# A change to a kernel

A Trainium2 kernel in raw Bass. Each change is traced through the code before it is run; then its result is given, and at the end why.

## The inputs

From the reference program:

~~~python
kernel_name = 'mk_adj_ffn_d1_adj_r2_925aa3'
_drawn_inputs = setup_inputs
def setup_inputs(seed: int=0):
    np.random.seed(seed)
    _w = jnp.asarray
    def _rec_inputs():
        import jax
        import jax.numpy as jnp
        _gk = jax.random.key(seed)
        x = -0.0003929 + 0.9999 * jax.random.normal(jax.random.fold_in(_gk, 1), (64, 128, 256), jnp.float32)
        _a = jax.random.bernoulli(jax.random.fold_in(_gk, 2), 0.0625, (128, 128))
        _a = jnp.logical_or(_a, jnp.swapaxes(_a, -1, -2))
        _a = jnp.logical_or(_a, jnp.eye(128, dtype=bool))
        _af = _a.astype(jnp.float32)
        _af = _af * jax.random.uniform(jax.random.fold_in(_gk, 3), (128, 128), jnp.float32, 0.05, 1)
        adj = _af
        return (x, adj)
    x, adj = _rec_inputs()
    def _L0_gnn_setup():
        import jax, jax.numpy as jnp
        import numpy as np
        B, N, F_IN, F_OUT = (16, 1024, 256, 256)
        key = jax.random.key(seed)
        k1, k2, k3 = jax.random.split(key, 3)
        x = jax.random.normal(k1, (B, N, F_IN), dtype=jnp.float32)
        adj = jax.random.uniform(k2, (N, N), dtype=jnp.float32)
        bound = np.sqrt(6.0 / F_OUT)
        weight = jax.random.uniform(k3, (F_IN, F_OUT), dtype=jnp.float32, minval=-bound, maxval=bound)
        bias = jnp.zeros((F_OUT,), dtype=jnp.float32)
        return {'x': x, 'adj': adj, 'weight': weight, 'bias': bias}
    _L0_gnn_all = _L0_gnn_setup()
    _L0_gnn_in = {k: v for k, v in _L0_gnn_all.items() if k in ('weight', 'bias')}
    del _L0_gnn_all
    def _L0_ffn_setup():
        import jax, jax.numpy as jnp
        import numpy as np
        D_MODEL = 256
        NUM_EXPERTS = 8
        TOP_K = 2
        FFN_MULT = 2
        HIDDEN = FFN_MULT * D_MODEL
        BATCH, SEQ = (4, 1024)
        key = jax.random.key(seed)
        k_x, k_g, k_bg, k_w1, k_w3, k_w2 = jax.random.split(key, 6)
        sd = 1.0 / np.sqrt(D_MODEL).astype(np.float32)
        sh = 1.0 / np.sqrt(HIDDEN).astype(np.float32)
        return {'x': jax.random.normal(k_x, (BATCH, SEQ, D_MODEL), dtype=jnp.float32), 'Wg': jax.random.normal(k_g, (D_MODEL, NUM_EXPERTS), dtype=jnp.float32) * sd, 'bg': jax.random.normal(k_bg, (NUM_EXPERTS,), dtype=jnp.float32) * 0.01, 'W1': jax.random.normal(k_w1, (NUM_EXPERTS, D_MODEL, HIDDEN), dtype=jnp.float32) * sd, 'W3': jax.random.normal(k_w3, (NUM_EXPERTS, D_MODEL, HIDDEN), dtype=jnp.float32) * sd, 'W2': jax.random.normal(k_w2, (NUM_EXPERTS, HIDDEN, D_MODEL), dtype=jnp.float32) * sh}
    _L0_ffn_all = _L0_ffn_setup()
    _L0_ffn_in = {k: v for k, v in _L0_ffn_all.items() if k in ('Wg', 'bg', 'W1', 'W3', 'W2')}
    del _L0_ffn_all
    return {'x': x, 'adj': adj, 'L0_gnn_weight': _L0_gnn_in['weight'], 'L0_gnn_bias': _L0_gnn_in['bias'], 'L0_ffn_Wg': _L0_ffn_in['Wg'], 'L0_ffn_bg': _L0_ffn_in['bg'], 'L0_ffn_W1': _L0_ffn_in['W1'], 'L0_ffn_W3': _L0_ffn_in['W3'], 'L0_ffn_W2': _L0_ffn_in['W2']}
def setup_inputs(seed=0):
    import zlib
    import numpy as np
    out = dict(_drawn_inputs(seed))
    spreads = {'L0_gnn_bias': (0.0, 0.1)}
    factors = {}
    for name, (base, spread) in spreads.items():
        noise = np.random.default_rng([zlib.crc32(name.encode()), seed]).standard_normal(out[name].shape)
        drawn = base * np.exp(spread * noise) if base else spread * noise
        out[name] = jnp.asarray(drawn.astype(out[name].dtype))
    for name, factor in factors.items():
        out[name] = (out[name] * factor).astype(out[name].dtype)
    return out
~~~

## The kernel

This version passes the check below. Parts that the changes do not touch are left out, as marked.

~~~python
from contextlib import ExitStack
import concourse.bass as bass
from concourse import mybir
ALU = mybir.AluOpType
ACT = mybir.ActivationFunctionType
F32 = mybir.dt.float32
F16 = mybir.dt.float16
BF16 = mybir.dt.bfloat16
I32 = mybir.dt.int32
U32 = mybir.dt.uint32
AX_X = mybir.AxisListType.X
MAX_OVER_PARTITIONS = bass.bass_isa.ReduceOp.max
P = 128
EPS = 1e-5
class Steps:
    def __init__(self, engine, semaphore):
        self.engine, self.semaphore, self.at, self.done = engine, semaphore, 0, 0
    def mark(self, instruction):
        instruction.then_inc(self.semaphore, 1)
        self.done += 1
    def wait(self):
        self.engine.wait_ge(self.semaphore, self.at + self.done)
# ... lines 23 to 27 left out
def build(nc, x, adj, gnn_w, gnn_b, wg, bg, w1, w3, w2, out):
    B, N, D = x.shape
    E, _, HID = w1.shape
    T = B * N
    TOP = 2
    assert N == P and D == 2 * P and HID == 4 * P and T % (4 * P) == 0
    KC = D // P
    HC = HID // P
    G = 4
    NG = T // (G * P)
    TILE = 2 * P
    NT = T * TOP // TILE + E - 1
    NTP = NT + 1
    REGION = T + TILE
    ROW = D + 8
    TOKEN, MARGIN, FIRST = D, D + 1, D + 2
    PIECE = KC * HID
    SLOT = 3 * PIECE
    PER_GROUP = G * P * TOP // TILE
    LEAD = 8
    ROUTED = LEAD - 1
    EARLY = ROUTED * PER_GROUP - (E - 1)
    PER_STEP = 3
    SQUARES, CUTS = 4, 4
    PAIR = 2
    FIRST_CUT = SQUARES + 1
    assert HC * D == PIECE and PAIR * SQUARES == E and PAIR * CUTS == E and FIRST_CUT + CUTS == LEAD + 1
    INTERLEAVED = PER_STEP * (NG - 2 - LEAD)
    assert (NG - LEAD) % 2 == 0 and INTERLEAVED < EARLY and (NT - EARLY) % 2 == 0
    X_SCALE = 2.0 ** 11
    DVE_LINKS = {"cut": 36, "tiles": 36}
    ROUTER = 4
    DOWN = (5, 7)
    TURN = 6
    SUM = 7
    tokens_in = x.rearrange("b n d -> (b n) d")
    routed = nc.dram_tensor("routed", (E * REGION + TILE, ROW), F32).ap()
    with ExitStack() as ctx:
        def sb(name, shape, dt):
            return ctx.enter_context(nc.sbuf_tensor(name, shape, dt))
        def sem(name):
            return ctx.enter_context(nc.semaphore(name))
        bank = [ctx.enter_context(nc.psum_tensor(f"bank{i}", [P, 512], F32)) for i in range(8)]
        ident32 = sb("ident32", [P, P], F32)
        ident16 = sb("ident16", [P, P], F16)
        before = sb("before", [P, P], BF16)
# ... lines 74 to 91 left out
        squares = shared[:, :].bitcast(BF16).rearrange("p (k w) -> p k w", k=PAIR)
        assert PAIR * SLOT == 6 * HC * TILE
        norm = sb("norm", [P, 4], F32)
# ... lines 95 to 181 left out
        std1_ready = sem("std1_ready")
        norm1_ready = sem("norm1_ready")
# ... lines 184 to 188 left out
        stats2_ready = sem("stats2_ready")
        std2_ready = sem("std2_ready")
        norm2_ready = sem("norm2_ready")
# ... lines 192 to 204 left out
        norm_ready = sem("norm_ready")
        root_ready = sem("root_ready")
# ... lines 207 to 209 left out
        w_low = sem("w_low")
        counts_ready = sem("counts_ready")
        pad_at_ready = sem("pad_at_ready")
        tiles_ready = sem("tiles_ready")
# ... lines 214 to 229 left out
        def phase1_steps(engine, step, between, steps=None):
            def pairs(n0, n1, kind):
                base = steps.at + steps.done if steps is not None else 0
                with engine.Fori(0, (n1 - n0) // 2) as i:
                    for k in range(2):
                        if steps is not None:
                            steps.restart(i * (2 * DVE_LINKS[kind]) + (base + k * DVE_LINKS[kind]))
                        step(i * 2 + (n0 + k), (n0 + k) % 2, kind)
                        assert steps is None or steps.done == DVE_LINKS[kind], (kind, steps.done)
                if steps is not None:
                    steps.restart(base + (n1 - n0) * DVE_LINKS[kind])
            for n in range(SQUARES):
                step(n, n % 2, "squares")
            step(SQUARES, SQUARES % 2, "scales")
            pairs(FIRST_CUT, LEAD + 1, "cut")
            between()
            step(LEAD + 1, (LEAD + 1) % 2, "tiles")
            pairs(LEAD + 2, NG - 2, "tiles")
            step(NG - 2, (NG - 2) % 2, "tiles")
            step(NG - 1, (NG - 1) % 2, "last")
            step(NG, NG % 2, "end")
        def early(n, par, k):
            return (n - (LEAD + 1)) * PER_STEP + k, ((par - (LEAD + 1)) * PER_STEP + k) % 2
        def tiles_after(engine, tile, after_first, late=lambda: None):
            for i in range(INTERLEAVED, EARLY):
                tile(i, i % 2)
                if i == INTERLEAVED:
                    after_first()
            late()
            with engine.Fori(0, (NT - EARLY) // 2 - 1) as i:
                for k in range(2):
                    tile(i * 2 + (EARLY + k), (EARLY + k) % 2)
            tile(NT - 2, (NT - 2) % 2)
            tile(NT - 1, (NT - 1) % 2)
        def is_first(n, k=1):
            return isinstance(n, int) and n < k
# ... lines 266 to 294 left out
            def step(n, par, kind):
                if kind == "squares":
                    load_weights(n)
                if kind != "end":
                    sp.wait_ge(h1_done, (n + 1) * G)
                    sp.dma_start(out[bass.ds(n * (G * P), G * P), :].rearrange("(t p) d -> p t d", p=P),
                                 h1[:, par, :, :]).then_inc(h1_stored[par], 16)
                    if not (isinstance(n, int) and n + 2 >= NG):
                        sp.dma_start(xg[:, par, :, :], tokens_in[bass.ds((n + 2) * (G * P), G * P), :].rearrange(
                            "(t p) d -> p t d", p=P)).then_inc(x_loaded[par], 16)
                if kind == "tiles":
                    for k in range(PER_STEP):
                        i, tile_par = early(n, par, k)
                        load_tile(i + 2, tile_par)
# ... lines 309 to 331 left out
        def _(pool):
# ... lines 333 to 362 left out
            def low_parts(n, par):
                for t in range(G):
                    pool.wait_ge(high_ready, n * G + t + 1)
                    nc.gpsimd.tensor_tensor(rows16[:, par, t, D:2 * D], xn2[:, par, t, :], rows16[:, par, t, 0:D],
                                            ALU.subtract).then_inc(low_ready, 1)
# ... lines 368 to 376 left out
            def add(i, par):
                pool.wait_ge(y_ready, i + 1)
                if not is_first(i):
                    pool.wait_ge(y_added, i * 32)
                pool.sem_inc(pool_passed)
                for c in range(2):
                    pool.indirect_dma_start(
                        out, bass.IndirectOffsetOnAxis(ap=target[:, par, c:c + 1], axis=0),
                        y[:, par, c, :], None, compute_op=ALU.add).then_inc(y_added, 16)
            def step(n, par, kind):
                if kind == "tiles":
                    low_parts(n - 1, 1 - par)
                    if is_first(n, LEAD + 2):
                        scatter(n - 2, par)
                    else:
                        i, tile_par = early(n, par, 0)
                        add(i - 1, 1 - tile_par)
                    add(*early(n, par, 0))
                    scatter(n - 1, 1 - par)
                    add(*early(n, par, 1))
                    return
                if kind == "last":
                    low_parts(n - 1, 1 - par)
                    scatter(n - 1, 1 - par)
                    return
                if kind == "end":
                    low_parts(n - 1, 1 - par)
                    add(INTERLEAVED - 1, (INTERLEAVED - 1) % 2)
                    scatter(n - 1, 1 - par)
                    return
                if not is_first(n):
                    low_parts(n - 1, 1 - par)
                if not is_first(n, 2):
                    scatter(n - 2, par)
            def stored(groups):
                pool.wait_ge(dump_stored, 16)
                for par in range(2):
                    pool.wait_ge(h1_stored[par], 16 * groups // 2)
            phase1_steps(pool, step, lambda: stored(LEAD))
            tiles_after(pool, add, lambda: None, lambda: stored(NG))
            pool.wait_ge(y_added, NT * 32)
        @block.scalar
        def _(act):
            act.wait_ge(degree_sum, 1)
            nc.scalar.activation(degree[:, 2:3], degree[:, 1:2], ACT.Sqrt).then_inc(degree_root, 1)
            def root(n, which, ready, done):
                act.wait_ge(ready, n + 1)
                nc.scalar.activation(std[:, which, :], mean_var[:, which, :, 1], ACT.Sqrt).then_inc(done, 1)
            def normalise1(n, par):
                act.wait_ge(norm1_ready, n + 1)
                for t in range(G):
                    nc.scalar.activation(xn[:, par, t, :], xg[:, par, t, :], ACT.Identity,
                                         bias=shift[:, 0, t:t + 1], scale=inv_std[:, 0, t:t + 1]
                                         ).then_inc(xn_ready, 1)
            def turn_x(i, par):
                act.wait_ge(x_turned, i + 1)
                nc.scalar.copy(xt[:, par, :, :, :].rearrange("p a c s -> p (a c s)"),
                               bank[TURN][:, :].bitcast(F16)).then_inc(xt_ready, 1)
            def tile(i, par, turn_next=True):
                def high(hc):
                    act.wait_ge(hid_ready, i * HC + hc + 1)
                    nc.scalar.copy(hh[:, par, 0, hc, :], hid[:, hc, :]).then_inc(hid_high, 1)
                if not is_first(i, 2):
                    act.wait_ge(down_ready, i - 1)
                for hc in range(HC):
                    act.wait_ge(up_ready, i * HC + hc + 1)
                    if not (is_first(i) and hc < 2):
                        act.wait_ge(hid_ready, i * HC + hc - 1)
                    nc.scalar.activation(silu[:, hc % 2, :], bank[hc][:, 0:TILE], ACT.Silu,
                                         scale=silu_scale[:, 0:1]).then_inc(silu_ready, 1)
                    if hc >= 1:
                        high(hc - 1)
                high(HC - 1)
                if turn_next and not (isinstance(i, int) and i == NT - 1):
                    turn_x(i + 1, 1 - par)
                act.wait_ge(margin_ready, i + 1)
                nc.scalar.activation(tanh[:, par, :], margin[:, par, :], ACT.Tanh, scale=0.5).then_inc(tanh_ready, 1)
            def take_z(n, t):
                act.wait_ge(z_ready, n * G + t + 1)
                if not (is_first(n) and t < 2):
                    act.wait_ge(gnn_ready, n * G + t - 1)
                nc.scalar.copy(zt[:, t % 2, :], bank[t % 2][:, 0:D]).then_inc(zt_ready, 1)
            def take_xn2(n, t):
                act.wait_ge(turned2, n * G + t + 1)
                if not (is_first(n) and t < 2):
                    act.wait_ge(logits_ready, n * G + t - 1)
                nc.scalar.copy(xn2t[:, t % 2, :], bank[t % 2][:, 0:D]).then_inc(xn2t_ready, 1)
            def normalise2(n, par):
                act.wait_ge(norm2_ready, n + 1)
                if not is_first(n, 2):
                    act.wait_ge(low_ready, (n - 1) * G)
                for t in range(G):
                    nc.scalar.activation(xn2[:, par, t, :], h1[:, par, t, :], ACT.Identity,
                                         bias=shift[:, 1, t:t + 1], scale=inv_std[:, 1, t:t + 1]
                                         ).then_inc(xn2_ready, 1)
            def high_parts(n, par, tiles):
                if not is_first(n, 2):
                    act.wait_ge(scattered[par], (n - par) * (8 * TOP * G))
                for t in tiles:
                    act.wait_ge(xn2_ready, n * G + t + 1)
                    nc.scalar.copy(rows16[:, par, t, 0:D], xn2[:, par, t, :]).then_inc(high_ready, 1)
            def square_weights(n, pieces):
                act.wait_ge(w_loaded[n], 48 * PAIR)
                if n >= 1:
                    act.wait_ge(squares_summed, n)
                for k, j in pieces:
                    at = (n * PAIR + k + 1) * SLOT + j * PIECE
                    nc.scalar.activation(squares[:, k, j * PIECE:(j + 1) * PIECE], weights[:, at:at + PIECE],
                                         ACT.Square).then_inc(squares_act, 1)
            def cut_weights(n, pieces):
                for piece in pieces:
                    e, j = (n - FIRST_CUT) * PAIR + piece // 3, piece % 3
                    act.wait_ge(w_low, e * 3 + (j + 1))
                    nc.scalar.activation(halves[:, bass.ds(e * (2 * SLOT) + j * 2 * PIECE, PIECE)],
                                         weights[:, bass.ds((e + 1) * SLOT + j * PIECE, PIECE)],
                                         ACT.Identity, scale=w_scale[:, 0:1]).then_inc(w_high, 1)
            root(0, 0, stats1_ready, std1_ready)
            act.wait_ge(x_loaded[0], 16)
            normalise1(0, 0)
            def lead_step(n, par, kind):
                def cut(*pieces):
                    if kind == "cut":
                        cut_weights(n, pieces)
                def square(*pieces):
                    if kind == "squares":
                        square_weights(n, pieces)
                take_z(n, 0)
                take_z(n, 1)
                root(n + 1, 0, stats1_ready, std1_ready)
                if not is_first(n):
                    high_parts(n - 1, 1 - par, range(0, 2))
                take_z(n, 2)
                cut(0)
                take_z(n, 3)
                if not is_first(n):
                    high_parts(n - 1, 1 - par, range(2, G))
                cut(1)
                square((0, 0))
                normalise1(n + 1, 1 - par)
                if not is_first(n):
                    take_xn2(n - 1, 0)
                    take_xn2(n - 1, 1)
                root(n, 1, stats2_ready, std2_ready)
                square((0, 1))
                if not is_first(n):
                    take_xn2(n - 1, 2)
                    take_xn2(n - 1, 3)
                cut(2, 3)
                normalise2(n, par)
                square((1, 0), (1, 1))
                if kind == "scales":
                    act.wait_ge(norm_ready, 1)
                    nc.scalar.activation(norm[:, 2:3], norm[:, 1:2], ACT.Sqrt).then_inc(root_ready, 1)
                cut(4, 5)
            def step(n, par, kind):
                more = not (isinstance(n, int) and n >= NG - 1)
                if kind == "last":
                    for t in range(G):
                        take_xn2(n - 1, t)
                    for t in range(G):
                        take_z(n, t)
                    root(n, 1, stats2_ready, std2_ready)
                    normalise2(n, par)
                    high_parts(n, par, range(G))
                    return
                if kind == "end":
                    take_xn2(n - 1, 0)
                    take_xn2(n - 1, 1)
                    turn_x(INTERLEAVED, INTERLEAVED % 2)
                    take_xn2(n - 1, 2)
                    take_xn2(n - 1, 3)
                    return
                if kind != "tiles":
                    lead_step(n, par, kind)
                    return
                for t in range(G):
                    take_z(n, t)
                if kind == "tiles":
                    turn_x(*early(n, par, 0))
                if more:
                    root(n + 1, 0, stats1_ready, std1_ready)
                root(n, 1, stats2_ready, std2_ready)
                if kind == "tiles":
                    tile(*early(n, par, 0), False)
                if not is_first(n):
                    take_xn2(n - 1, 0)
                    take_xn2(n - 1, 1)
                    if kind == "tiles":
                        turn_x(*early(n, par, 1))
                    take_xn2(n - 1, 2)
                    take_xn2(n - 1, 3)
                if kind == "tiles":
                    normalise2(n, par)
                    tile(*early(n, par, 1))
                    if more:
                        normalise1(n + 1, 1 - par)
                    high_parts(n, par, range(G))
                    tile(*early(n, par, 2), False)
            phase1_steps(act, step, lambda: high_parts(LEAD, LEAD % 2, range(G)))
            tiles_after(act, tile, lambda: None)
        @block.vector
        def _(dve):
# ... lines 579 to 581 left out
            link(nc.vector.tensor_reduce(degree[:, 0:1], adj_sb[:, :], AX_X, ALU.add))
            nc.vector.tensor_scalar(degree[:, 1:2], degree[:, 0:1], 2.0 ** -126, None, ALU.max).then_inc(degree_sum, 1)
            mark(nc.vector.tensor_scalar(degree[:, 0:1], degree[:, 0:1], 0.0, None, ALU.is_gt))
            dve.wait_ge(degree_root, 1)
# ... lines 586 to 606 left out
            def statistics1(n, par):
                dve.wait_ge(x_loaded[par], ((n - par) * 8) + 16)
                for t in range(G):
                    mark(nc.vector.bn_stats(stats[:, 0, t, :], xg[:, par, t, :]))
                steps.wait()
                dve.sem_inc(dve_passed)
                stats_of(xg, 0, stats1_ready)
            def inverse(n, which, std_ready, ready, scale):
                dve.wait_ge(std_ready, n + 1)
                link(nc.vector.reciprocal(inv_std[:, which, :], std[:, which, :]))
                if scale != 1.0:
                    link(nc.vector.tensor_scalar(inv_std[:, which, :], inv_std[:, which, :], scale, None, ALU.mult))
                nc.vector.scalar_tensor_tensor(shift[:, which, :], mean_var[:, which, :, 0], -1.0,
                                               inv_std[:, which, :], ALU.mult, ALU.mult).then_inc(ready, 1)
            def residual(n, par, tiles=range(G)):
                if not is_first(n, 2):
                    dve.wait_ge(h1_stored[par], (n - par) * 8)
                for t in tiles:
                    dve.wait_ge(gnn_ready, n * G + t + 1)
                    nc.vector.tensor_tensor(h1[:, par, t, :], bank[2 + t % 2][:, 0:D], xg[:, par, t, :], ALU.add
                                            ).then_inc(h1_done, 1)
                    if t >= 1:
                        dve.wait_ge(h1_done, n * G + t)
                        mark(nc.vector.bn_stats(stats[:, 1, t - 1, :], h1[:, par, t - 1, :]))
                if G - 1 not in tiles:
                    return
                dve.wait_ge(h1_done, n * G + G)
                mark(nc.vector.bn_stats(stats[:, 1, G - 1, :], h1[:, par, G - 1, :]))
                steps.wait()
                dve.sem_inc(dve_passed)
                stats_of(h1, 1, stats2_ready)
# ... lines 638 to 672 left out
            def places(n, par):
                dve.wait_ge(before_ready, n + 1)
                link(nc.vector.tensor_tensor(place[:, :, :], bank[ROUTER][:, 0:G * E].rearrange("p (t e) -> p t e", t=G),
                                             region_of[:, :].unsqueeze(1).to_broadcast([P, G, E]), ALU.add))
                for k in range(TOP):
                    mark(nc.vector.tensor_tensor(place_of[:, k, :, :], onehot[:, k, :, :], place[:, :, :], ALU.mult))
                steps.wait()
                link(nc.vector.tensor_reduce(slot_of[:, :, :], place_of[:, :, :, :], AX_X, ALU.add))
                nc.vector.tensor_copy(slot_index[:, par, :, :], slot_of[:, :, :]).then_inc(places_ready, 1)
# ... lines 682 to 760 left out
            def tile(i, par, turn_next=True):
                def low(hc):
                    dve.wait_ge(hid_high, i * HC + hc + 1)
                    nc.vector.tensor_tensor(hh[:, par, 1, hc, :], hid[:, hc, :], hh[:, par, 0, hc, :],
                                            ALU.subtract).then_inc(hid_low, 1)
                for hc in range(HC):
                    dve.wait_ge(silu_ready, i * HC + hc + 1)
                    if not is_first(i):
                        dve.wait_ge(hid_low, (i - 1) * HC + hc + 1)
                    nc.vector.scalar_tensor_tensor(hid[:, hc, :], bank[hc][:, TILE:2 * TILE], up_scale[:, 0:1],
                                                   silu[:, hc % 2, :], ALU.mult, ALU.mult).then_inc(hid_ready, 1)
                    if hc >= 1:
                        low(hc - 1)
                low(HC - 1)
                read_meta(i, par)
                if not is_first(i):
                    scale_y(i - 1, 1 - par)
                dve.wait_ge(tanh_ready, i + 1)
                nc.vector.tensor_scalar(gate[:, par, :], tanh[:, par, :], 1.0, y_scale[:, 0:1], ALU.add, ALU.mult
                                        ).then_inc(gate_ready, 1)
            def scale_y(i, par):
                dve.wait_ge(gate_ready, i + 1)
                dve.wait_ge(down_ready, i + 1)
                for c in range(2):
                    last = nc.vector.tensor_scalar(y[:, par, c, :], bank[DOWN[par]][:, c * D:(c + 1) * D],
                                                   gate[:, par, c:c + 1], None, ALU.mult)
                last.then_inc(y_ready, 1)
            dve.wait_ge(consts_ready, 1)
            statistics1(0, 0)
            inverse(0, 0, std1_ready, norm1_ready, 1.0)
            def lead_step(n, par, kind):
                def low(*pieces):
                    if kind == "cut":
                        low_weights(n, pieces)
                def square(k):
                    if kind != "squares":
                        return
                    dve.wait_ge(w_loaded[n], 48 * PAIR)
                    if n >= 1:
                        dve.wait_ge(squares_summed, n)
                    piece = weights[:, (n * PAIR + k + 2) * SLOT - PIECE:(n * PAIR + k + 2) * SLOT]
                    nc.vector.tensor_tensor(squares[:, k, SLOT - PIECE:SLOT], piece, piece, ALU.mult
                                            ).then_inc(squares_dve, 1)
                statistics1(n + 1, 1 - par)
                if not is_first(n, 2):
                    route(n - 2, par)
                inverse(n + 1, 0, std1_ready, norm1_ready, 1.0)
                residual(n, par, range(0, 2))
                if not is_first(n, 2):
                    places(n - 2, par)
                low(0)
                square(0)
                residual(n, par, range(2, G))
                inverse(n, 1, std2_ready, norm2_ready, X_SCALE)
                square(1)
                low(1, 2, 3, 4, 5)
                if kind == "scales":
                    dve.wait_ge(squares_summed, SQUARES)
                    nc.vector.tensor_reduce(norm[:, 0:1], bank[SUM][:, :], AX_X, ALU.max).then_inc(sum_taken, 1)
                    dve.wait_ge(sum_taken, 1)
                    nc.vector.tensor_scalar(norm[:, 1:2], norm[:, 0:1], 1.05, 2.0 ** -60, ALU.mult, ALU.max
                                            ).then_inc(norm_ready, 1)
                    scales()
            def step(n, par, kind):
                if kind == "last":
                    route(n - 1, 1 - par)
                    residual(n, par, range(0, 2))
                    places(n - 1, 1 - par)
                    residual(n, par, range(2, G))
                    inverse(n, 1, std2_ready, norm2_ready, X_SCALE)
                    return
                if kind == "end":
                    route(n - 1, 1 - par)
                    return
                if kind != "tiles":
                    lead_step(n, par, kind)
                    return
                residual(n, par, range(0, 2))
                statistics1(n + 1, 1 - par)
                if is_first(n, LEAD + 2):
                    places(n - 2, par)
                residual(n, par, range(2, G))
                tile(*early(n, par, 0))
                inverse(n + 1, 0, std1_ready, norm1_ready, 1.0)
                inverse(n, 1, std2_ready, norm2_ready, X_SCALE)
                route(n - 1, 1 - par)
                tile(*early(n, par, 1))
                places(n - 1, 1 - par)
                tile(*early(n, par, 2))
            def table_and_route():
                early_table()
                route(LEAD - 1, (LEAD - 1) % 2)
# ... lines 853 to 859 left out
        def _(pe):
# ... lines 861 to 865 left out
            def z(n, par, t):
                pe.wait_ge(xn_ready, n * G + t + 1)
                for c in range(KC):
                    mm = nc.tensor.matmul(bank[t % 2][:, c * P:(c + 1) * P], xn[:, par, t, c * P:(c + 1) * P],
                                          adj_t[:, :], start=True, stop=True)
                mm.then_inc(z_ready, 1)
            def gnn(n, t):
                pe.wait_ge(zt_ready, n * G + t + 1)
                if not (is_first(n) and t < 2):
                    pe.wait_ge(h1_done, n * G + t - 1)
                o = bank[2 + t % 2][:, 0:D]
                nc.tensor.matmul(o, ones[0:3, :], bias3[:, :], start=True, stop=False)
                for c in range(KC):
                    mm = nc.tensor.matmul(o, zt[:, t % 2, c * P:(c + 1) * P], gw_sb[:, c, :],
                                          start=False, stop=(c == KC - 1))
                mm.then_inc(gnn_ready, 1)
            def turn2(n, par, t):
                pe.wait_ge(xn2_ready, n * G + t + 1)
                for c in range(KC):
                    mm = nc.tensor.transpose(bank[t % 2][:, c * P:(c + 1) * P],
                                             xn2[:, par, t, c * P:(c + 1) * P], ident32[:, :])
                mm.then_inc(turned2, 1)
# ... lines 888 to 895 left out
            def picks_before(n, par):
                pe.wait_ge(picks_ready, n + 1)
                o = bank[ROUTER]
                nc.tensor.matmul(o[:, 0:G * E], before[:, :], picks[:, :, :].rearrange("p t e -> p (t e)"),
                                 start=True, stop=False)
                for t in range(G - 1):
                    nc.tensor.matmul(o[:, (t + 1) * E:G * E], ones[:, :],
                                     picks[:, t, :].unsqueeze(1).to_broadcast([P, G - 1 - t, E]),
                                     start=False, stop=False)
                nc.tensor.matmul(o[:, 0:G * E], ones[:, :], running[:, par, :].unsqueeze(1).to_broadcast([P, G, E]),
                                 start=False, stop=True).then_inc(before_ready, 1)
            def sum_squares(n):
                for k in range(PAIR):
                    pe.wait_ge(squares_act, (n * PAIR + k + 1) * 2)
                    pe.wait_ge(squares_dve, n * PAIR + k + 1)
                    for j in range(SLOT // 512):
                        mm = nc.tensor.matmul(bank[SUM][:, :], ones[:, :], squares[:, k, j * 512:(j + 1) * 512],
                                              start=(n == 0 and k == 0 and j == 0),
                                              stop=(n == SQUARES - 1 and k == PAIR - 1 and j == SLOT // 512 - 1))
                mm.then_inc(squares_summed, 1)
            def counts(groups, in_bank):
                pe.wait_ge(running_ready, groups)
                pe.wait_ge(places_ready, groups)
                nc.tensor.matmul(bank[in_bank][:, 0:E], ones[:, :], running[:, groups % 2, :], start=True, stop=True
                                 ).then_inc(counts_ready, 1)
            def turn_x(i, par):
                pe.wait_ge(rows_loaded[par], (i - par) * 8 + 16)
                if not is_first(i):
                    pe.wait_ge(xt_ready, i)
                o = bank[TURN][:, :].bitcast(F16)
                for c in range(2):
                    for part in range(2):
                        for k in range(KC):
                            at = (part * KC + k) * TILE + c * P
                            mm = nc.tensor.transpose(o[:, at:at + P],
                                                     xr16[:, par, c, part * D + k * P:part * D + (k + 1) * P],
                                                     ident16[:, :])
                mm.then_inc(x_turned, 1)
# ... lines 934 to 946 left out
            def tile(i, par, turn_next=True, h1_taken=None):
                w = pe.value_load(tile_weights[0:1, bass.ds(i, 1)], min_val=0, max_val=(E - 1) * 2 * SLOT)
                pe.wait_ge(xt_ready, i + 1)
                for hc in range(HC):
                    if not is_first(i):
                        pe.wait_ge(hid_ready, (i - 1) * HC + hc + 1)
                    if hc == 2 and h1_taken is not None:
                        pe.wait_ge(h1_done, h1_taken)
                    for side in range(2):
                        terms = [(k, a, b) for k in range(KC) for a, b in ((0, 0), (0, 1), (1, 0))]
                        for j, (k, a, b) in enumerate(terms):
                            mm = nc.tensor.matmul(
                                bank[hc][:, side * TILE:(side + 1) * TILE],
                                halves[:, bass.ds(w + ((2 * side + a) * PIECE + k * HID + hc * P), P)],
                                xt[:, par, b, k, :], start=(j == 0), stop=(j == len(terms) - 1))
                    mm.then_inc(up_ready, 1)
                if turn_next and not (isinstance(i, int) and i == NT - 1):
                    turn_x(i + 1, 1 - par)
                if not is_first(i):
                    down(i - 1, 1 - par)
            def finish(n, par, before_router=lambda: None):
                turn2(n, par, 0)
                turn2(n, par, 1)
                before_router()
                router(n, 0)
                for t in range(1, G):
                    if t + 1 < G:
                        turn2(n, par, t + 1)
                    router(n, t)
            def step(n, par, kind):
                if kind == "end":
                    finish(n - 1, 1 - par, lambda: turn_x(INTERLEAVED, INTERLEAVED % 2))
                    return
                if kind == "last":
                    finish(n - 1, 1 - par)
                if kind != "end":
                    z(n, par, 0)
                    for t in range(G):
                        if t + 1 < G:
                            z(n, par, t + 1)
                        if kind == "tiles" and t == 3:
                            turn_x(*early(n, par, 0))
                        gnn(n, t)
                        if t == 1 and kind == "last":
                            picks_before(n - 1, 1 - par)
                        elif t == 1 and (kind != "tiles" or is_first(n, LEAD + 2)) and not is_first(n, 2):
                            picks_before(n - 2, par)
                if is_first(n, LEAD + 2) and kind == "tiles":
                    pe.wait_ge(tiles_ready, 1)
                    pe.wait_ge(w_low, 3 * E + 3)
                if kind == "tiles":
                    i, tile_par = early(n, par, 0)
                    tile(i, tile_par, False, (n + 1) * G)
                    pe.wait_ge(hid_ready, (i + 1) * HC)
                if kind in ("squares", "scales") and n >= 1:
                    sum_squares(n - 1)
                if kind == "tiles":
                    finish(n - 1, 1 - par, lambda: turn_x(*early(n, par, 1)))
                    tile(*early(n, par, 1))
                    picks_before(n - 1, 1 - par)
                elif kind != "last" and not is_first(n):
                    finish(n - 1, 1 - par)
                if kind == "tiles":
                    i, tile_par = early(n, par, 2)
                    tile(i, tile_par, False)
                    pe.wait_ge(hid_ready, (i + 1) * HC)
            def last_counts():
                picks_before(NG - 1, (NG - 1) % 2)
                counts(NG, ROUTER)
            phase1_steps(pe, step, lambda: counts(ROUTED, SUM))
            tiles_after(pe, tile, last_counts, lambda: pe.wait_ge(tiles_ready, 2))
            down(NT - 1, (NT - 1) % 2)
_INS = ["x", "adj", "L0_gnn_weight", "L0_gnn_bias", "L0_ffn_Wg", "L0_ffn_bg", "L0_ffn_W1", "L0_ffn_W3", "L0_ffn_W2"]
PAD_ROWS = 2 * P
def kernel(**inputs):
# ... lines 1022 to 1027 left out
    for name in _INS:
        a = _np.ascontiguousarray(inputs[name])
        arrays[f"in_{name}_dram"] = a
        args.append(nc.dram_tensor(f"in_{name}_dram", a.shape, _mybir.dt.from_np(a.dtype), kind="ExternalInput").ap())
    b, n, d = inputs["x"].shape
    out = nc.dram_tensor("out_0_dram", (b * n + PAD_ROWS, d), F32, kind="ExternalOutput").ap()
# ... lines 1034 to 1037 left out
~~~

## The check

Each version is built for the chip and then run in the instruction-level simulator with its race detector on. The run must end, and the outputs must be finite and agree with the reference within bounds. A version can fail by a data race, a semaphore race, a deadlock, NaN or inf, wrong values, a read of memory that it has not written, or a refusal by the build. The simulator fills memory that was never written with NaN and refuses most reads of bytes that still belong to an earlier tile.

## Change 1, to the kernel above

~~~diff
--- before.py
+++ after.py
@@ -44,16 +44,16 @@
     PIECE = KC * HID
     SLOT = 3 * PIECE
     PER_GROUP = G * P * TOP // TILE
-    LEAD = 8
+    LEAD = 7
     ROUTED = LEAD - 1
     EARLY = ROUTED * PER_GROUP - (E - 1)
-    PER_STEP = 3
+    PER_STEP = 2
     SQUARES, CUTS = 4, 4
     PAIR = 2
-    FIRST_CUT = SQUARES + 1
+    FIRST_CUT = SQUARES
     assert HC * D == PIECE and PAIR * SQUARES == E and PAIR * CUTS == E and FIRST_CUT + CUTS == LEAD + 1
     INTERLEAVED = PER_STEP * (NG - 2 - LEAD)
-    assert (NG - LEAD) % 2 == 0 and INTERLEAVED < EARLY and (NT - EARLY) % 2 == 0
+    assert (NG - LEAD) % 2 == 1 and INTERLEAVED < EARLY and (NT - EARLY) % 2 == 0
     X_SCALE = 2.0 ** 11
     DVE_LINKS = {"cut": 36, "tiles": 36}
     ROUTER = 4
@@ -241,10 +241,12 @@
             for n in range(SQUARES):
                 step(n, n % 2, "squares")
             step(SQUARES, SQUARES % 2, "scales")
-            pairs(FIRST_CUT, LEAD + 1, "cut")
+            pairs(FIRST_CUT + 1, LEAD, "cut")
+            step(LEAD, LEAD % 2, "cut")
             between()
             step(LEAD + 1, (LEAD + 1) % 2, "tiles")
-            pairs(LEAD + 2, NG - 2, "tiles")
+            step(LEAD + 2, (LEAD + 2) % 2, "tiles")
+            pairs(LEAD + 3, NG - 2, "tiles")
             step(NG - 2, (NG - 2) % 2, "tiles")
             step(NG - 1, (NG - 1) % 2, "last")
             step(NG, NG % 2, "end")
@@ -393,7 +395,6 @@
                         add(i - 1, 1 - tile_par)
                     add(*early(n, par, 0))
                     scatter(n - 1, 1 - par)
-                    add(*early(n, par, 1))
                     return
                 if kind == "last":
                     low_parts(n - 1, 1 - par)
@@ -422,9 +423,9 @@
             def root(n, which, ready, done):
                 act.wait_ge(ready, n + 1)
                 nc.scalar.activation(std[:, which, :], mean_var[:, which, :, 1], ACT.Sqrt).then_inc(done, 1)
-            def normalise1(n, par):
+            def normalise1(n, par, tiles=range(G)):
                 act.wait_ge(norm1_ready, n + 1)
-                for t in range(G):
+                for t in tiles:
                     nc.scalar.activation(xn[:, par, t, :], xg[:, par, t, :], ACT.Identity,
                                          bias=shift[:, 0, t:t + 1], scale=inv_std[:, 0, t:t + 1]
                                          ).then_inc(xn_ready, 1)
@@ -432,7 +433,7 @@
                 act.wait_ge(x_turned, i + 1)
                 nc.scalar.copy(xt[:, par, :, :, :].rearrange("p a c s -> p (a c s)"),
                                bank[TURN][:, :].bitcast(F16)).then_inc(xt_ready, 1)
-            def tile(i, par, turn_next=True):
+            def tile(i, par, turn_next=True, between=lambda hc: None):
                 def high(hc):
                     act.wait_ge(hid_ready, i * HC + hc + 1)
                     nc.scalar.copy(hh[:, par, 0, hc, :], hid[:, hc, :]).then_inc(hid_high, 1)
@@ -446,6 +447,7 @@
                                          scale=silu_scale[:, 0:1]).then_inc(silu_ready, 1)
                     if hc >= 1:
                         high(hc - 1)
+                    between(hc)
                 high(HC - 1)
                 if turn_next and not (isinstance(i, int) and i == NT - 1):
                     turn_x(i + 1, 1 - par)
@@ -461,15 +463,15 @@
                 if not (is_first(n) and t < 2):
                     act.wait_ge(logits_ready, n * G + t - 1)
                 nc.scalar.copy(xn2t[:, t % 2, :], bank[t % 2][:, 0:D]).then_inc(xn2t_ready, 1)
-            def normalise2(n, par):
+            def normalise2(n, par, tiles=range(G)):
                 act.wait_ge(norm2_ready, n + 1)
                 if not is_first(n, 2):
                     act.wait_ge(low_ready, (n - 1) * G)
-                for t in range(G):
+                for t in tiles:
                     nc.scalar.activation(xn2[:, par, t, :], h1[:, par, t, :], ACT.Identity,
                                          bias=shift[:, 1, t:t + 1], scale=inv_std[:, 1, t:t + 1]
                                          ).then_inc(xn2_ready, 1)
-            def high_parts(n, par, tiles):
+            def high_parts(n, par, tiles=range(G)):
                 if not is_first(n, 2):
                     act.wait_ge(scattered[par], (n - par) * (8 * TOP * G))
                 for t in tiles:
@@ -495,7 +497,7 @@
             normalise1(0, 0)
             def lead_step(n, par, kind):
                 def cut(*pieces):
-                    if kind == "cut":
+                    if kind in ("scales", "cut"):
                         cut_weights(n, pieces)
                 def square(*pieces):
                     if kind == "squares":
@@ -506,73 +508,67 @@
                 if not is_first(n):
                     high_parts(n - 1, 1 - par, range(0, 2))
                 take_z(n, 2)
-                cut(0)
+                if kind == "cut":
+                    cut(0)
                 take_z(n, 3)
                 if not is_first(n):
                     high_parts(n - 1, 1 - par, range(2, G))
-                cut(1)
+                if kind == "cut":
+                    cut(1)
                 square((0, 0))
                 normalise1(n + 1, 1 - par)
                 if not is_first(n):
                     take_xn2(n - 1, 0)
                     take_xn2(n - 1, 1)
                 root(n, 1, stats2_ready, std2_ready)
+                if kind == "scales":
+                    act.wait_ge(norm_ready, 1)
+                    nc.scalar.activation(norm[:, 2:3], norm[:, 1:2], ACT.Sqrt).then_inc(root_ready, 1)
                 square((0, 1))
                 if not is_first(n):
                     take_xn2(n - 1, 2)
                     take_xn2(n - 1, 3)
+                if kind == "scales":
+                    cut(0, 1)
                 cut(2, 3)
                 normalise2(n, par)
                 square((1, 0), (1, 1))
-                if kind == "scales":
-                    act.wait_ge(norm_ready, 1)
-                    nc.scalar.activation(norm[:, 2:3], norm[:, 1:2], ACT.Sqrt).then_inc(root_ready, 1)
                 cut(4, 5)
             def step(n, par, kind):
-                more = not (isinstance(n, int) and n >= NG - 1)
                 if kind == "last":
+                    high_parts(n - 1, 1 - par)
                     for t in range(G):
                         take_xn2(n - 1, t)
                     for t in range(G):
                         take_z(n, t)
                     root(n, 1, stats2_ready, std2_ready)
                     normalise2(n, par)
-                    high_parts(n, par, range(G))
-                    return
-                if kind == "end":
+                elif kind == "end":
                     take_xn2(n - 1, 0)
                     take_xn2(n - 1, 1)
                     turn_x(INTERLEAVED, INTERLEAVED % 2)
                     take_xn2(n - 1, 2)
                     take_xn2(n - 1, 3)
-                    return
-                if kind != "tiles":
-                    lead_step(n, par, kind)
-                    return
-                for t in range(G):
-                    take_z(n, t)
-                if kind == "tiles":
+                    high_parts(n - 1, 1 - par)
+                elif kind == "tiles":
+                    def first_fill(hc):
+                        normalise1(n + 1, 1 - par, [hc])
+                        high_parts(n - 1, 1 - par, [hc])
+                    for t in range(G):
+                        take_z(n, t)
                     turn_x(*early(n, par, 0))
-                if more:
                     root(n + 1, 0, stats1_ready, std1_ready)
-                root(n, 1, stats2_ready, std2_ready)
-                if kind == "tiles":
-                    tile(*early(n, par, 0), False)
-                if not is_first(n):
+                    root(n, 1, stats2_ready, std2_ready)
+                    tile(*early(n, par, 0), False, first_fill)
                     take_xn2(n - 1, 0)
                     take_xn2(n - 1, 1)
-                    if kind == "tiles":
-                        turn_x(*early(n, par, 1))
+                    turn_x(*early(n, par, 1))
                     take_xn2(n - 1, 2)
                     take_xn2(n - 1, 3)
-                if kind == "tiles":
-                    normalise2(n, par)
-                    tile(*early(n, par, 1))
-                    if more:
-                        normalise1(n + 1, 1 - par)
-                    high_parts(n, par, range(G))
-                    tile(*early(n, par, 2), False)
-            phase1_steps(act, step, lambda: high_parts(LEAD, LEAD % 2, range(G)))
+                    tile(*early(n, par, 1), False, lambda hc: normalise2(n, par, [hc]))
+                else:
+                    lead_step(n, par, kind)
+            phase1_steps(act, step, lambda: None)
             tiles_after(act, tile, lambda: None)
         @block.vector
         def _(dve):
@@ -790,7 +786,7 @@
             inverse(0, 0, std1_ready, norm1_ready, 1.0)
             def lead_step(n, par, kind):
                 def low(*pieces):
-                    if kind == "cut":
+                    if kind in ("scales", "cut"):
                         low_weights(n, pieces)
                 def square(k):
                     if kind != "squares":
@@ -808,19 +804,22 @@
                 residual(n, par, range(0, 2))
                 if not is_first(n, 2):
                     places(n - 2, par)
-                low(0)
+                if kind == "cut":
+                    low(0)
                 square(0)
-                residual(n, par, range(2, G))
-                inverse(n, 1, std2_ready, norm2_ready, X_SCALE)
-                square(1)
-                low(1, 2, 3, 4, 5)
                 if kind == "scales":
                     dve.wait_ge(squares_summed, SQUARES)
                     nc.vector.tensor_reduce(norm[:, 0:1], bank[SUM][:, :], AX_X, ALU.max).then_inc(sum_taken, 1)
                     dve.wait_ge(sum_taken, 1)
                     nc.vector.tensor_scalar(norm[:, 1:2], norm[:, 0:1], 1.05, 2.0 ** -60, ALU.mult, ALU.max
                                             ).then_inc(norm_ready, 1)
+                residual(n, par, range(2, G))
+                inverse(n, 1, std2_ready, norm2_ready, X_SCALE)
+                square(1)
+                if kind == "scales":
                     scales()
+                    low(0)
+                low(1, 2, 3, 4, 5)
             def step(n, par, kind):
                 if kind == "last":
                     route(n - 1, 1 - par)
@@ -828,25 +827,22 @@
                     places(n - 1, 1 - par)
                     residual(n, par, range(2, G))
                     inverse(n, 1, std2_ready, norm2_ready, X_SCALE)
-                    return
-                if kind == "end":
+                elif kind == "end":
                     route(n - 1, 1 - par)
-                    return
-                if kind != "tiles":
+                elif kind == "tiles":
+                    residual(n, par, range(0, 2))
+                    statistics1(n + 1, 1 - par)
+                    if is_first(n, LEAD + 2):
+                        places(n - 2, par)
+                    residual(n, par, range(2, G))
+                    inverse(n + 1, 0, std1_ready, norm1_ready, 1.0)
+                    inverse(n, 1, std2_ready, norm2_ready, X_SCALE)
+                    tile(*early(n, par, 0))
+                    route(n - 1, 1 - par)
+                    tile(*early(n, par, 1))
+                    places(n - 1, 1 - par)
+                else:
                     lead_step(n, par, kind)
-                    return
-                residual(n, par, range(0, 2))
-                statistics1(n + 1, 1 - par)
-                if is_first(n, LEAD + 2):
-                    places(n - 2, par)
-                residual(n, par, range(2, G))
-                tile(*early(n, par, 0))
-                inverse(n + 1, 0, std1_ready, norm1_ready, 1.0)
-                inverse(n, 1, std2_ready, norm2_ready, X_SCALE)
-                route(n - 1, 1 - par)
-                tile(*early(n, par, 1))
-                places(n - 1, 1 - par)
-                tile(*early(n, par, 2))
             def table_and_route():
                 early_table()
                 route(LEAD - 1, (LEAD - 1) % 2)
@@ -973,43 +969,50 @@
                     if t + 1 < G:
                         turn2(n, par, t + 1)
                     router(n, t)
+            def gnn_products(n, par, before_gnn=lambda t: None):
+                z(n, par, 0)
+                for t in range(G):
+                    if t + 1 < G:
+                        z(n, par, t + 1)
+                    before_gnn(t)
+                    gnn(n, t)
             def step(n, par, kind):
                 if kind == "end":
                     finish(n - 1, 1 - par, lambda: turn_x(INTERLEAVED, INTERLEAVED % 2))
-                    return
-                if kind == "last":
+                elif kind == "last":
                     finish(n - 1, 1 - par)
-                if kind != "end":
-                    z(n, par, 0)
-                    for t in range(G):
-                        if t + 1 < G:
-                            z(n, par, t + 1)
-                        if kind == "tiles" and t == 3:
+                    gnn_products(n, par, lambda t: picks_before(n - 1, 1 - par) if t == 2 else None)
+                elif kind == "tiles":
+                    def before_gnn(t):
+                        if t == 2 and is_first(n, LEAD + 2):
+                            picks_before(n - 2, par)
+                        if t == 3:
                             turn_x(*early(n, par, 0))
-                        gnn(n, t)
-                        if t == 1 and kind == "last":
-                            picks_before(n - 1, 1 - par)
-                        elif t == 1 and (kind != "tiles" or is_first(n, LEAD + 2)) and not is_first(n, 2):
-                            picks_before(n - 2, par)
-                if is_first(n, LEAD + 2) and kind == "tiles":
-                    pe.wait_ge(tiles_ready, 1)
-                    pe.wait_ge(w_low, 3 * E + 3)
-                if kind == "tiles":
+                    gnn_products(n, par, before_gnn)
                     i, tile_par = early(n, par, 0)
+                    if is_first(n, LEAD + 2):
+                        pe.wait_ge(tiles_ready, 1)
+                        pe.wait_ge(w_low, 3 * E + 3)
                     tile(i, tile_par, False, (n + 1) * G)
                     pe.wait_ge(hid_ready, (i + 1) * HC)
-                if kind in ("squares", "scales") and n >= 1:
-                    sum_squares(n - 1)
-                if kind == "tiles":
                     finish(n - 1, 1 - par, lambda: turn_x(*early(n, par, 1)))
-                    tile(*early(n, par, 1))
+                    i, tile_par = early(n, par, 1)
+                    tile(i, tile_par, False)
                     picks_before(n - 1, 1 - par)
-                elif kind != "last" and not is_first(n):
-                    finish(n - 1, 1 - par)
-                if kind == "tiles":
-                    i, tile_par = early(n, par, 2)
-                    tile(i, tile_par, False)
                     pe.wait_ge(hid_ready, (i + 1) * HC)
+                else:
+                    def before_gnn(t):
+                        if t != 2:
+                            return
+                        if not is_first(n, 2):
+                            picks_before(n - 2, par)
+                        if kind == "scales":
+                            sum_squares(n - 1)
+                    gnn_products(n, par, before_gnn)
+                    if kind == "squares" and n >= 1:
+                        sum_squares(n - 1)
+                    if not is_first(n):
+                        finish(n - 1, 1 - par)
             def last_counts():
                 picks_before(NG - 1, (NG - 1) % 2)
                 counts(NG, ROUTER)
~~~

### Trace

1. The diff, hunk by hunk.
- Constants: LEAD 8 to 7, PER_STEP 3 to 2, FIRST_CUT 5 to 4, parity assert.
- `phase1_steps`: "cut" pair loop shortened plus a static step; one more static "tiles" step.
- Pool: `add(*early(n, par, 1))` removed (`y_ready`, `y_added`, `pool_passed`).
- ACT: `normalise1`, `normalise2`, `high_parts` take `tiles`; `tile` gains `between`.
- ACT `lead_step`: cuts in "scales"; `norm` Sqrt moved ahead (`norm_ready`, `root_ready`, `w_low`, `halves`).
- ACT `step`: `high_parts(n - 1)` deferred; normalisations placed inside `tile`.
- DVE `lead_step`: `bank[SUM]` reduce moved ahead; `scales()`, `low` in "scales".
- DVE `step`: `inverse` ahead of `tile`; third tile gone.
- PE: `gnn_products`; `sum_squares(3)` inside step 4; `picks_before` after tile 1; third tile gone.

2. Numbers. T = 8192, NG = 16, NT = 64 + 7 = 71, PER_GROUP = 4, ROUTED = 6, EARLY = 24 − 7 = 17, INTERLEAVED = 2·7 = 14. Asserts: 4 + 4 = 8; 9 % 2 = 1; 14 < 17; 54 % 2 = 0. All hold. Steps: squares 0–3, scales 4, pairs(5, 7), cut 7, tiles 8, 9, pairs(10, 14), 14, last 15, end 16. Tiles 0,1 at n = 8; 12,13 at n = 14. `early` parity is k. Cuts cover e = 0..7 over n = 4..7.

3. Does the `DVE_LINKS` assert of 36 survive? The "cut" body is unchanged. In "tiles" one `tile` call is gone. Its printed lines carry no `link` or `mark`; it calls `read_meta`, partly left out, so its links cannot be counted here. No build refusal is shown by the printed lines.

4. Pool adds. n = 8: add(0). n = 9: add(1), add(2). n = 14: add(11), add(12). End: add(13). `tiles_after` starts at 14. Each tile is added once and `i * 32` stays consistent. `scale_y(i − 1)` runs in DVE tile(i), so add(2m) needs DVE tile(2m+1), which lies in the same step.

5. Deadlock in "scales"? PE at t = 2 runs `sum_squares(3)`, needing `squares_act` 16 and `squares_dve` 8, both from step 3. DVE then waits `squares_summed` 4 after `residual(0..1)`; gnn(4,0), gnn(4,1) precede the sum on PE. ACT order: root(4, 1) waits `stats2_ready` 5 from `residual(2..3)`, then Sqrt on `norm_ready`, produced earlier by DVE. `scales()` follows `inverse(4, 1)`, which needs `std2_ready` 5, issued before the Sqrt. ACT's `cut(0, 1)` waits `w_low >= 1`; `scales` and `low_weights` are partly left out. Between the Sqrt and the cut ACT waits only on `turned2` and `logits_ready`, which PE gives without DVE's late work. No cycle appears.

6. Does the cut of step 4 overwrite storage that `sum_squares(3)` reads? The cut follows `norm_ready`, which follows `squares_summed >= 4`, attached to the last matmul; the Trainium skill, TensorE page, states that matmuls complete in program order. That chain closes it.

7. Deadlock in "tiles". Pool `low_parts(n − 1)` needs `high_ready`, now given in ACT's first tile of step n. `high_parts(n − 1)` waits `scattered[1 − par]` for group n − 3, scattered in Pool step n − 2. `normalise2(n)` waits `low_ready >= (n − 1)·4`, from Pool step n − 1. `normalise1(n+1)` needs `norm1_ready`, and DVE's `inverse` calls now precede its tile; they need the roots, which ACT issues before its tile. `normalise2` inside tile 1 needs `norm2_ready`, already given. "last": ACT `high_parts(14)` first, Pool `low_parts(14)`, scatter(14). "end": `high_parts(15)` comes last on ACT; Pool waits for it, then add(13), which needs DVE tile(14) in `tiles_after`, as add(17) and tile(18) were placed before; that tile needs `turn_x(14)` from the end step, which precedes. Progress is possible throughout.

8. `xn[:, 1 − par]` write in `first_fill`: last read by z(n − 1), whose results ACT took in step n − 1 through `z_ready`. Ordered. `shift[:, 0]` is rewritten by `inverse(n + 2, 0)` after `std1_ready` from root(n + 2), issued on ACT after `normalise1(n+1)`. The `xg` reload for group n + 3 waits `h1_done` of n + 1, which follows gnn, z and `xn_ready`. Closed by that chain.

9. `h1[:, par]` read by `normalise2(n)`: rewritten by `residual(n + 2)`, behind `gnn_ready`, behind `zt_ready` of step n + 2. `xn2[:, par]`: readers are turn2(n − 2), taken by `take_xn2` in step n − 1, and ACT's `high_parts(n − 2)` and Pool, closed by `high_ready` and `low_ready`.

10. Banks 0 and 1 at the start of a step. z(n+1, 0) writes bank 0 after `pe.wait_ge(hid_ready, (i + 1) * HC)`, kept at the end of the step; DVE's reads follow `silu_ready`. Banks 2, 3 likewise. PE tile 1 writes bank 0 after router(n − 1, 3), which is partly left out; `take_xn2` feeds it.

11. `bank[ROUTER]`. `picks_before(n − 1)` waits `picks_ready >= n`, from `route(n − 1)`. `places(n − 1)` now ends DVE step n and reads `bank[ROUTER][:, 0:G * E]`. The next writer is router(n, 0) in PE step n + 1. Before it PE waits `h1_done >= (n + 2)·4` in tile 0, and those increments come from DVE residuals issued after `places`, which has `link` waits after its read. Ordered for tiles steps.

12. The same bank at the step 14 to "last" boundary. PE "last" starts with `finish(14)`: turn2(14, 0) waits `xn2_ready >= 57`, then router(14, 0) writes logits. Is it ordered after DVE's `places(13)`? In the passing code DVE ran tile 1, `places(n − 1)`, tile 2, and PE ended the step on `hid_ready >= (i + 1) * HC` of tile 2, whose increments came after `places`. Now DVE runs `tile(13)` and then `places(13)`, and PE's closing wait is `hid_ready >= 56`, met inside `tile(13)`, before `places(13)` is issued.

13. Other routes to an order. `xn2_ready` 57–60 come from ACT tile 13, tied to `norm2_ready` and, from 58 on, to `hid_ready` of tile 13. ACT "last": `high_parts(14)` waits `scattered[0] >= 14·64`, which counts groups 0..12 of parity 0; scatter(12) needs only places(12). `take_xn2(14, 0)` waits `turned2` and `logits_ready` of group 13. Scatter(13), which would follow places(13), counts on parity 1. No printed wait links places(13) to router(14, 0).

14. Is the router's target bank 4? `router` is partly left out. The call is named for `ROUTER = 4`; banks 0–3, 5, 6, 7 are assigned to z/turn2, gnn, DOWN, TURN, SUM. `finish` in tiles steps shows no printed wait on `places_ready`, whereas `counts` waits on it explicitly before writing ROUTER. The printed ordering that the diff removes is the tile-2 `hid_ready` wait. The Trainium skill, PSUM page, states that two engines on one bank and quadrant collide whatever the addresses, so disjoint columns do not help. DVE after `hid_ready` 56 still has low(2), low(3), `read_meta`, `scale_y(12)` and the gate to do before reading the bank.

15. Remaining places. "last": route(14) needs logits, `picks_before(14)` comes at t = 2 after gnn(15, 1). "end": router(15) follows `xn2_ready` from `normalise2(15)`, behind `inverse(15, 1)`, after places(14). No new operand type, tile or space is added.

16. Weighing. A build refusal from the link count would come first but rests on unprinted lines. No deadlock was found. The printed lines show the order between DVE's read of `bank[ROUTER]` in `places(13)` and PE's `finish(14)` lost with the third tile, and this gap exists on every schedule. The run is forecast to stop on a data race on PSUM bank 4 at step 15.

Verdict before the run: it fails with a data race (chance of passing: 25 in 100).

### Result

The version failed with a semaphore race.

~~~text
SemaphoreRace: Pool (I-850) waits for semaphore $111 h1_stored1 >= 56, which can be met part-way through SP (I-116) (incremented it to 64): on hardware the wait may pass before all of it has landed.
~~~

## Trying a fix

The message names Pool's wait for `h1_stored1 >= 56` and an SP store that raises it to 64. No step of the trace found it. Each store of `h1` adds 16 to `h1_stored[par]`, and groups alternate in parity. `stored(LEAD)` waits on both counters for `16 * groups // 2`. With the old `LEAD = 8` that was 64, four whole stores each; `LEAD = 7` makes it 56, three and a half. Groups 0 to 6 comprise four even ones (64) and three odd ones (48). So 56 can pass while the store of group 7 is still landing. A repair can count whole stores for each parity: `(groups + 1 - par) // 2`. Changing the helper mends both counters and keeps `LEAD = 7`; `stored(NG)` still gives 128 for both.

~~~diff
--- before.py
+++ after.py
@@ -413,5 +413,5 @@
                 pool.wait_ge(dump_stored, 16)
                 for par in range(2):
-                    pool.wait_ge(h1_stored[par], 16 * groups // 2)
+                    pool.wait_ge(h1_stored[par], 16 * ((groups + 1 - par) // 2))
             phase1_steps(pool, step, lambda: stored(LEAD))
             tiles_after(pool, add, lambda: None, lambda: stored(NG))
~~~

The waits become 64 and 48, both whole stores. `residual` waits for the previous store of its parity before `h1` is rewritten and stored again, so a later increment follows the counted ones. No deadlock is added: those stores belong to steps 0 to 6. The feared gap on `bank[ROUTER]` may show next, but the lead steps also need an order from `places` to `router`, so a left-out wait on `places_ready` is likely. Left-out parity counts remain the main risk. Chance of passing: 77 in 100.

The patched version passed the check.

The run confirms that whole-store counts for each parity pass the check; the patched version was not run on a chip. The patch removes the reported partial count and keeps `LEAD = 7`. For what the early adds need it likely only quiets the check, as the next section explains. On `h1_stored0` it likely waits for more than they need: 64 takes in the whole store of group 6, while the early tiles likely need groups 0 to 5 alone, `early_table` being left out. The forecast's wait on `places_ready` in `router` is a guess at left-out lines, which the pass does not prove.

## Why change 1 failed

The rule is in the Trainium skill, "DMA: Bandwidth & Descriptors": a DMA's engines count up separately and only the full 16 means landed, so waits go on multiples of 16. Before the change an even `LEAD` kept the shared formula on one. On `h1_stored1`, reaching 56 implies that groups 1, 3 and 5 have landed, because `residual(7)` waits for 48 before group 7 can be stored. On `h1_stored0` it implies the same of groups 0, 2 and 4, through the wait in `residual(6)`. So on a chip likely nothing that the early adds need was missing; likely only the checker objects.

The trace in hindsight. No step visited `stored`. Step 1 noted "LEAD 8 to 7", and step 2 recomputed the derived constants, the asserts and the step list, but not the argument of `stored`. Step 4, "Pool adds", counted the adds and skipped the wait ahead of add(0).

Steps 12 to 14 and 16 built a race on `bank[ROUTER]` between `places(13)` and `finish(14)`. Step 13 closed on "No printed wait links places(13) to router(14, 0)", although the body of `router` is left out, and step 14 inferred its bank from the name and by elimination. Step 16's "this gap exists on every schedule" was unsupported: the patched version keeps those lines, and the race detector reported nothing there. That pass settles nothing about the chip. The link-count doubt of step 3 did not arise, since the kernel built. Step 7's "scattered in Pool step n − 2" is wrong for n = 8 and 9, where groups 5 and 6 are scattered in Pool step n − 1; that is still an earlier step, so nothing followed from it.

To carry over. When a change alters a constant, substitute the new value into every use of it, unchanged lines included. Check that each wait on a DMA semaphore still counts whole transfers on that semaphore, 16 for each; where transfers are split by parity, count each parity by itself.
